# A change to a kernel

A Trainium2 kernel in raw Bass. Each change is traced through the code before it is run; then its result is given, and at the end why.

## The inputs

From the reference program:

~~~python
kernel_name = 'mk_adaln_ffn_d1_seqx_r8_fa4d2c'
_drawn_inputs = setup_inputs
def setup_inputs(seed: int=0):
    np.random.seed(seed)
    _w = jnp.asarray
    def _rec_inputs():
        import jax
        import jax.numpy as jnp
        _rk = jax.random.key(seed)
        x = -0.000125 + 0.9999 * jax.random.normal(jax.random.fold_in(_rk, 1), (128, 32, 512), jnp.float32)
        _lenS = 32 - jax.random.randint(jax.random.fold_in(_rk, 7), (128,), 0, max(1, 32 // 4) + 1, jnp.int32)
        _lenS2 = 32 - jax.random.randint(jax.random.fold_in(_rk, 8), (128,), 0, max(1, 32 // 4) + 1, jnp.int32)
        cond_128 = 0.0061147 + 1.02565 * jax.random.normal(jax.random.fold_in(_rk, 11), (128, 128), jnp.float32)
        fside_S_0 = -0.022604 + 0.987366 * jax.random.normal(jax.random.fold_in(_rk, 12), (32,), jnp.float32)
        return (x, cond_128, fside_S_0)
    x, cond_128, fside_S_0 = _rec_inputs()
    def _L0_cond_setup():
        import jax, jax.numpy as jnp
        import numpy as np
        from jax import lax
        N, C_IN, L = (32, 32, 512)
        C_OUT, K, GROUPS = (32, 9, 4)
        C_DIM, PAD, STRIDE = (128, 4, 1)
        key = jax.random.key(seed)
        k1, k2, k3, k4, k5 = jax.random.split(key, 5)
        x = jax.random.normal(k1, (N, C_IN, L), dtype=jnp.float32)
        c = jax.random.normal(k2, (N, C_DIM), dtype=jnp.float32)
        weight = jax.random.normal(k3, (C_OUT, C_IN // GROUPS, K), dtype=jnp.float32)
        c_weight = jax.random.normal(k4, (C_OUT, C_DIM), dtype=jnp.float32)
        bias = jax.random.normal(k5, (C_OUT,), dtype=jnp.float32)
        return {'x': x, 'c': c, 'weight': weight, 'c_weight': c_weight, 'bias': bias}
    _L0_cond_all = _L0_cond_setup()
    _L0_cond_in = {k: v for k, v in _L0_cond_all.items() if k in ('weight', 'c_weight')}
    del _L0_cond_all
    def _L0_ffn_setup():
        import jax, jax.numpy as jnp
        import numpy as np
        D = 512
        F = 1376
        B, S = (4, 256)
        key = jax.random.key(seed)
        k_x, k_g, k_u, k_d = jax.random.split(key, 4)
        scale = 0.02
        return {'x': jax.random.normal(k_x, (B, S, D), dtype=jnp.float32), 'W_gate': jax.random.normal(k_g, (F, D), dtype=jnp.float32) * scale, 'W_up': jax.random.normal(k_u, (F, D), dtype=jnp.float32) * scale, 'W_down': jax.random.normal(k_d, (D, F), dtype=jnp.float32) * scale}
    _L0_ffn_all = _L0_ffn_setup()
    _L0_ffn_in = {k: v for k, v in _L0_ffn_all.items() if k in ('W_gate', 'W_up', 'W_down')}
    del _L0_ffn_all
    return {'x': x, 'cond_128': cond_128, 'fside_S_0': fside_S_0, 'L0_cond_weight': _L0_cond_in['weight'], 'L0_cond_c_weight': _L0_cond_in['c_weight'], 'L0_ffn_W_gate': _L0_ffn_in['W_gate'], 'L0_ffn_W_up': _L0_ffn_in['W_up'], 'L0_ffn_W_down': _L0_ffn_in['W_down']}
def setup_inputs(seed=0):
    import zlib
    import numpy as np
    out = dict(_drawn_inputs(seed))
    spreads = {}
    factors = {}
    for name, (base, spread) in spreads.items():
        noise = np.random.default_rng([zlib.crc32(name.encode()), seed]).standard_normal(out[name].shape)
        drawn = base * np.exp(spread * noise) if base else spread * noise
        out[name] = jnp.asarray(drawn.astype(out[name].dtype))
    for name, factor in factors.items():
        out[name] = (out[name] * factor).astype(out[name].dtype)
    return out
~~~

## The kernel

This version passes the check below. Parts that the changes do not touch are left out, as marked.

~~~python
from contextlib import ExitStack
import concourse.bass as bass
from concourse import mybir
F32 = mybir.dt.float32
F32R = mybir.dt.float32r
BF16 = mybir.dt.bfloat16
ALU = mybir.AluOpType
ACT = mybir.ActivationFunctionType
P = 128
def adaln_ffn(nc, x, cond, bias, conv_w, ctx_w, w_gate, w_up, w_down, out):
    N, CH, L = x.shape
    _, CG, TAPS = conv_w.shape
    F = w_gate.shape[0]
    G = CH // CG
    PAD = TAPS // 2
    R = P // CG
    KC = L // P
    JJ = P // R
    WB = 4
    STEPS = L // R // WB
    TOK = WB * P
    OB = TOK // N
    FC = -(-F // P)
# ... lines 24 to 26 left out
    QN = HALO + R
    TB0 = (R - HALO) * CG
    ROW = L + PAD
# ... lines 30 to 56 stand in the diff
        def ps(name, shape):
            return ctx.enter_context(nc.psum_tensor(name, shape, F32))
        def sem(name):
            return ctx.enter_context(nc.semaphore(name))
# ... lines 61 to 82 stand in the diff
        res = sb("res", [P, OB, L])
        ctxb = sb("ctxb", [P, G, P])
        toep = sb("toep", [P, G, QN, CG])
        ta_hi = sb("ta_hi", [P, P], F32R)
# ... lines 87 to 89 left out
        ident = sb("ident", [P, P])
# ... lines 91 to 102 left out
        acc = ps("acc", [P, OB, L])
        gate_ps = ps("gate_ps", [P, TOK])
        up_ps = ps("up_ps", [P, TOK])
        xt_ps = ps("xt_ps", [P, WB * P])
        conv_ps = ps("conv_ps", [P, WB * P])
        small_in = sem("small_in")
        consts = sem("consts")
        setup_t = sem("setup_t")
        parts = sem("parts")
# ... lines 112 to 123 stand in the diff
        blocking = sem("blocking")
        x_blocked = sem("x_blocked")
        x_turned = sem("x_turned")
        xt_hi_done = sem("xt_hi_done")
        xt_lo_done = sem("xt_lo_done")
        t_hi_done = sem("t_hi_done")
# ... lines 130 to 136 stand in the diff
        gate_done = sem("gate_done")
        sig_done = sem("sig_done")
        silu_done = sem("silu_done")
        up_done = sem("up_done")
        g_done = sem("g_done")
        g_hi_done = sem("g_hi_done")
        g_lo_done = sem("g_lo_done")
        g_read = sem("g_read")
        y_done = sem("y_done")
# ... lines 146 to 162 stand in the diff
            return ((hi_w, hi_x), (lo_w, hi_x), (hi_w, lo_x))
        def x_place(grp, i):
            return x_first[:, i - 1] if isinstance(grp, int) and i > 0 else x_in[:]
# ... lines 166 to 193 stand in the diff
            return win
        block = ctx.enter_context(nc.Block())
        @block.sync
        def _(sp):
            def stage_chunk(grp, i):
# ... lines 199 to 235 stand in the diff
                    load_x(sp, g + 1, 0)
                store_y(2 * g)
                if conv:
                    for i in range(KC):
                        if i < KC - 1:
                            sp.wait_ge(x_blocked, STEPS * (g + 1) + 2 * i + 2)
# ... lines 242 to 250 left out
        def _(pool):
# ... lines 252 to 260 left out
            pool.affine_select(out=sel, in_=sel, compare_op=ALU.not_equal, fill=1.0, base=0,
                               pattern=[[-1, TAPS], [-TAPS, CG]], channel_multiplier=1).then_inc(consts, 1)
            def block_x(grp, k):
                if isinstance(grp, int):
# ... lines 265 to 293 stand in the diff
        @block.tensor
        def _(pe):
            def setup_transposes():
                pe.wait_ge(consts, 7)
                pe.wait_ge(small_in, 4 * LD)
# ... lines 299 to 301 left out
            def setup_products():
# ... lines 303 to 310 left out
                for g in range(G):
                    pe.matmul(conv_ps[:, g * P:(g + 1) * P], ctx_w_rep[:, g, :, :], cond_t, start=True, stop=False)
                    mm = pe.matmul(conv_ps[:, g * P:(g + 1) * P], bias_rep[:, g, :, :], ones, start=False, stop=True)
                mm.then_inc(setup_mm, 1)
            def turn_x(grp, k):
                pe.wait_ge(x_blocked, STEPS * grp + k + 1)
                if isinstance(grp, int) and k == 0:
                    pe.wait_ge(setup_c, 1)
# ... lines 319 to 325 stand in the diff
                pe.wait_ge(xt_lo_done, STEPS * grp + 1)
                if isinstance(grp, int):
                    pe.wait_ge(setup_done, 2)
                else:
                    pe.wait_ge(conv_out, CPG * grp)
                passes = split3(tb_hi, tb_lo, xt_hi, xt_lo)
                for n, (t, v) in enumerate(passes):
# ... lines 333 to 385 stand in the diff
                    if f == FC - 1 and tt < OB - 1:
                        mm.then_inc(y_done, 1)
                mm.then_inc(g_read, 1)
            setup_transposes()
            turn_x(0, 0)
            setup_products()
# ... lines 392 to 430 stand in the diff
                return act.activation(dst, src, ACT.Copy)
            def split_toep(grp):
                if isinstance(grp, int):
                    act.wait_ge(setup_done, 1)
                else:
                    act.wait_ge(conv_done, CPG * grp)
                hi(ta_hi[:], toep[:, bass.ds(grp, 1), HALO:QN, :])
                hi(tb_hi[:, TB0:P], toep[:, bass.ds(grp, 1), 0:HALO, :]).then_inc(t_hi_done, 1)
            def split_x(grp, k):
                if k >= 2:
                    act.wait_ge(conv_done, CPG * grp + k)
                elif not isinstance(grp, int):
                    act.wait_ge(conv_done, CPG * grp)
                act.wait_ge(x_turned, STEPS * grp + k + 1)
                at = (k % 2) * WB * P
                last = hi(xt_hi[:, at:at + WB * P], xt_ps[:])
                if k % 2 == 0 and k > 0:
                    last = hi(xt_hi[:, 2 * WB * P:], xt_ps[:, 0:P])
# ... lines 449 to 463 stand in the diff
                        act.wait_ge(up_done, FC * blk)
                    hi(h_hi[:, i, :], stage[:, half, i, :]).then_inc(h_hi_done, 1)
            def sigmoid(s, f, first=False):
                act.wait_ge(gate_done, s + 1)
                if not first:
# ... lines 469 to 526 stand in the diff
                return dve.tensor_tensor(dst, src, hi_part.bitcast(F32), ALU.subtract)
            def turn_small():
# ... lines 529 to 536 left out
                dve.tensor_copy(cond_t, xt_ps[:, 2 * P:3 * P])
                dve.tensor_copy(ctx_w_rep, xt_ps[:, P:P + CH].rearrange("d (g a o) -> d g a o", g=G, a=1)
                                .broadcast_to([P, G, R, CG]))
# ... lines 540 to 557 stand in the diff
                lo(tb_lo[:, TB0:P], toep[:, bass.ds(grp, 1), 0:HALO, :], tb_hi[:, TB0:P]).then_inc(t_lo_done, 1)
            def split_x(grp, k):
                dve.wait_ge(xt_hi_done, STEPS * grp + k + 1)
                at = (k % 2) * WB * P
                last = lo(xt_lo[:, at:at + WB * P], xt_ps[:], xt_hi[:, at:at + WB * P])
                if k % 2 == 0 and k > 0:
                    last = lo(xt_lo[:, 2 * WB * P:], xt_ps[:, 0:P], xt_hi[:, 2 * WB * P:])
# ... lines 565 to 586 stand in the diff
                last = dve.tensor_tensor(to[:, w0:w0 + n, :], conv_ps[:, 0:n * P].rearrange("p (w n) -> p w n", w=n),
                                         ctxb[:, bass.ds(grp, 1), :].broadcast_to([P, n, P]), ALU.add)
                if k == STEPS - 1:
                    dve.tensor_tensor(to[0:HEAD0, JJ - 1, :], conv_ps[0:HEAD0, n * P:(n + 1) * P],
                                      ctxb[0:HEAD0, bass.ds(grp, 1), :], ALU.add)
                    dve.wait_ge(conv_out, CPG * grp + 1)
                    last = dve.tensor_copy(to[HEAD0:P, JJ - 1, :], head[HEAD0:P, :])
                last.then_inc(conv_out, 1)
            def split_h(blk, half):
                for i in range(KC):
                    dve.wait_ge(h_hi_done, KC * blk + i + 1)
                    lo(h_lo[:, i, :], stage[:, half, i, :], h_hi[:, i, :]).then_inc(h_lo_done, 1)
            def silu(s, f):
                dve.wait_ge(sig_done, s + 1)
                w = width(f)
                dve.tensor_tensor(act_f[0:w, :], gate_ps[0:w, :], act_f[0:w, :], ALU.mult).then_inc(silu_done, 1)
            def gated(s, f):
                dve.wait_ge(up_done, s + 1)
                dve.wait_ge(silu_done, s + 1)
                w = width(f)
                dve.tensor_tensor(act_f[0:w, :], up_ps[0:w, :], act_f[0:w, :], ALU.mult).then_inc(g_done, 1)
            def split_g(s, f, slot):
                dve.wait_ge(g_hi_done, s + 1)
                w = width(f)
                lo(g_lo[0:w, slot, :], act_f[0:w, :], g_hi[0:w, slot, :]).then_inc(g_lo_done, 1)
            def add_residual(blk):
                for tt in range(OB):
                    dve.wait_ge(res_loaded[tt], LD * (blk + 1))
# ... lines 615 to 665 stand in the diff
    import concourse.bacc as bacc
# ... lines 667 to 669 left out
    for name in _INS:
        a = np.ascontiguousarray(inputs[name])
        arrays[f"in_{name}"] = a
        args.append(nc.dram_tensor(f"in_{name}", a.shape, mybir.dt.from_np(a.dtype), kind="ExternalInput").ap())
    args.append(nc.dram_tensor("out_y", inputs["x"].shape, F32, kind="ExternalOutput").ap())
# ... lines 675 to 677 left out
~~~

## The check

Each version is built for the chip and then run in the instruction-level simulator with its race detector on. The run must end, and the outputs must be finite and agree with the reference within bounds. A version can fail by a data race, a semaphore race, a deadlock, NaN or inf, wrong values, a read of memory that it has not written, or a refusal by the build. The simulator fills memory that was never written with NaN and refuses most reads of bytes that still belong to an earlier tile.

## Change 1, to the kernel above

~~~diff
--- before.py
+++ after.py
@@ -30,27 +30,33 @@
     assert N == P and CG == 8 and R == 16 and KC == 4 and QN % 2 == 0 and CH * CG * TAPS == conv_w.shape[0] * conv_w.shape[1] * conv_w.shape[2]
     def width(fc):
         return min(P, F - fc * P)
-    GU_LOADS = -(-FC // 2)
-    LOADS = 2 * GU_LOADS + KC
-    GU_UNITS = 2 * FC
-    D_PARTS = -(-FC // 4)
-    UNITS = GU_UNITS + KC * D_PARTS
-    UNITS_PER_STEP = 3
-    NSLOT = 6
+    GATE, UP, DOWN = range(3)
+    EC = 6
+    E = 2 * EC
+    PER_STEP = (1, 1, 1, 1, 1, 1, 1, 1)
     NPERM = 3
     PERM_AHEAD = 2
-    def unit_load(u):
-        if u < GU_UNITS:
-            return (u // FC) * GU_LOADS + (u % FC) // 2
-        return 2 * GU_LOADS + (u - GU_UNITS) // D_PARTS
-    def last_unit(load):
-        return max(u for u in range(UNITS) if unit_load(u) == load)
-    def permuter(u):
-        return ("ACT", "POOL", "ACT")[u % 3]
-    def permuted(u):
-        return sum(permuter(v) == permuter(u) for v in range(u + 1))
-    def units_of(k):
-        return range(UNITS_PER_STEP * k, min(UNITS_PER_STEP * (k + 1), UNITS))
+    NLATE = 4
+    NDOWN = 2
+    assert EC >= 3
+    def late_before_up(f):
+        return ([(DOWN, 0)] if f == 0 else []) + ([(GATE, f + 2)] if EC <= f + 2 < FC else [])
+    def late_after_up(f):
+        return ([(UP, f + 2)] if EC <= f + 2 < FC else []) + ([(DOWN, f + 1)] if f + 1 < FC else [])
+    units = [(kind, fc) for fc in range(EC) for kind in (GATE, UP)]
+    for f in range(FC):
+        units += late_before_up(f) + late_after_up(f)
+    UNITS = len(units)
+    number = {unit: n for n, unit in enumerate(units)}
+    def gu(v):
+        return (v % 2, v // 2)
+    def permuter(v):
+        return "POOL" if v >= E and v % 2 == 1 else "ACT"
+    def permuted(v):
+        return sum(permuter(w) == permuter(v) for w in range(v + 1))
+    def early_at(k):
+        first = sum(PER_STEP[:k])
+        return range(min(first, E), min(first + PER_STEP[k], E) if k < STEPS else E)
     with ExitStack() as ctx:
         def sb(name, shape, dt=F32, stack=ctx):
             return stack.enter_context(nc.sbuf_tensor(name, shape, dt))
@@ -61,22 +67,24 @@
         wgu_hi = sb("wgu_hi", [P, KC, 2, F], F32R)
         wgu_lo = sb("wgu_lo", [P, KC, 2, F], F32R)
         with ExitStack() as early:
-            w_nat = sb("w_nat", [P, NSLOT, 2, ROW], F32, early)
-            w_perm = sb("w_perm", [P, NPERM, L], F32, early)
+            w_early = sb("w_early", [P, E, ROW], F32, early)
+            perm_early = sb("perm_early", [P, NPERM, L], F32, early)
             x_first = sb("x_first", [P, KC - 1, CG, P], F32, early)
         wd_hi = sb("wd_hi", [P, FC, L], F32R)
         wd_lo = sb("wd_lo", [P, FC, L], F32R)
-        with ExitStack() as early:
-            wd_nat = sb("wd_nat", [P, KC, F], F32, early)
         h_hi = sb("h_hi", [P, KC, TOK], F32R)
         h_lo = sb("h_lo", [P, KC, TOK], F32R)
         g_hi = sb("g_hi", [P, 2, TOK], F32R)
         g_lo = sb("g_lo", [P, 2, TOK], F32R)
         stage = sb("stage", [P, 2, KC, TOK])
+        with ExitStack() as late:
+            w_late = sb("w_late", [P, NLATE, ROW], F32, late)
+            perm_late = sb("perm_late", [P, NPERM, L], F32, late)
+            down_nat = sb("down_nat", [P, NDOWN, KC, P], F32, late)
+        xt_hi = sb("xt_hi", [P, (2 * WB + 1) * P], F32R)
+        xt_lo = sb("xt_lo", [P, (2 * WB + 1) * P], F32R)
         x_in = sb("x_in", [P, CG, P])
         x_blk = sb("x_blk", [P, WB, R, CG])
-        xt_hi = sb("xt_hi", [P, (2 * WB + 1) * P], F32R)
-        xt_lo = sb("xt_lo", [P, (2 * WB + 1) * P], F32R)
         win = sb("win", [P, JJ, P])
         head = sb("head", [P, P])
         act_f = sb("act_f", [P, TOK])
@@ -112,12 +120,14 @@
         setup_c = sem("setup_c")
         setup_mm = sem("setup_mm")
         setup_done = sem("setup_done")
-        w_loaded = [sem(f"w_loaded{i}") for i in range(NSLOT)]
-        wd_loaded = [sem(f"wd_loaded{i}") for i in range(KC)]
+        w_loaded = [sem(f"w_loaded{i}") for i in range(E)]
+        late_loaded = [sem(f"late_loaded{i}") for i in range(NLATE)]
+        down_loaded = [sem(f"down_loaded{i}") for i in range(NDOWN)]
         w_wrapped = sem("w_wrapped")
         w_permuted = {e: sem(f"w_permuted_{e}") for e in ("ACT", "POOL")}
         w_turned = sem("w_turned")
         w_hi_done = sem("w_hi_done")
+        w_lo_done = sem("w_lo_done")
         acc_free = sem("acc_free")
         x_first_loaded = [sem(f"x_first_loaded{i}") for i in range(KC)]
         x_loaded = sem("x_loaded")
@@ -130,7 +140,7 @@
         t_lo_done = sem("t_lo_done")
         conv_done = sem("conv_done")
         conv_out = sem("conv_out")
-        staged = [sem(f"staged{i}") for i in range(KC)]
+        staged = [[sem(f"staged{half}_{i}") for i in range(KC)] for half in range(2)]
         h_hi_done = sem("h_hi_done")
         h_lo_done = sem("h_lo_done")
         h_read = sem("h_read")
@@ -146,17 +156,15 @@
         res_loaded = [sem(f"res_loaded{i}") for i in range(OB)]
         y_stored = [sem(f"y_stored{i}") for i in range(OB)]
         def weight_views(u, wgu, wd):
-            bank = acc[:, u % OB, :].rearrange("p (i f) -> p i f", f=P)
-            if u < GU_UNITS:
-                which, fc = u // FC, u % FC
-                w = width(fc)
-                return [(wgu[:, :, which, fc * P:fc * P + w], bank[:, :, 0:w])]
-            dq, part = (u - GU_UNITS) // D_PARTS, (u - GU_UNITS) % D_PARTS
-            f0, f1 = 4 * part, min(4 * part + 4, F // P)
-            views = [(wd[:, f0:f1, dq * P:(dq + 1) * P], bank[:, 0:f1 - f0, :])]
-            if part == D_PARTS - 1 and F % P:
-                views.append((wd[0:F % P, f1, dq * P:(dq + 1) * P], bank[0:F % P, f1 - f0, :]))
-            return views
+            kind, fc = units[u]
+            w = width(fc)
+            if u < E:
+                bank = acc[:, u % OB, :]
+            else:
+                bank = (xt_ps, conv_ps)[(u - E) % 2][:]
+            if kind == DOWN:
+                return wd[0:w, fc, :], bank[0:w, :]
+            return wgu[:, :, kind, fc * P:fc * P + w], bank.rearrange("p (i f) -> p i f", f=P)[:, :, 0:w]
         CPG = STEPS + 1
         LD = 16
         def split3(hi_w, lo_w, hi_x, lo_x):
@@ -166,28 +174,37 @@
         def load_x(eng, grp, i):
             eng.dma_start(x_place(grp, i), x[:, bass.ds(grp * CG, CG), i * P:(i + 1) * P]
                           ).then_inc(x_first_loaded[i] if isinstance(grp, int) else x_loaded, LD)
-        def copy_block(eng, grp, k):
+        def blocks(grp, k):
+            if isinstance(grp, int) and k % 2 == 1:
+                return act_f[:].rearrange("n (b r c) -> n b r c", b=WB, r=R)
+            return x_blk
+        def copy_block(copy, grp, k):
             r0 = (k % 2) * WB * R
-            eng.tensor_copy(x_blk[:], x_place(grp, k // 2)[:, :, r0:r0 + WB * R].rearrange("n c (b r) -> n b r c", r=R)
-                            ).then_inc(x_blocked, 1)
-        def permute_w(eng, copy, u):
-            n, w = unit_load(u), width(u % FC)
-            eng.wait_ge(w_wrapped, n + 1)
-            if u >= NPERM:
-                eng.wait_ge(w_turned, u - NPERM + 1)
-            copy(w_perm[0:w, u % NPERM, :].rearrange("f (i p j) -> f i p j", i=KC, p=R),
-                 w_nat[0:w, n % NSLOT, u % FC % 2, PAD:ROW].rearrange("f (i j p) -> f i p j", i=KC, p=R)
-                 ).then_inc(w_permuted[permuter(u)], 1)
-        def load_w(eng, n):
-            if n >= NSLOT:
-                eng.wait_ge(w_turned, last_unit(n - NSLOT) + 1)
-            w, j = (w_gate, w_up)[n // GU_LOADS], n % GU_LOADS
-            rows = w[2 * P * j:min(2 * P * (j + 1), F), :]
-            if rows.shape[0] == 2 * P:
-                dst, src = w_nat[:, n % NSLOT, :, 0:L], rows.rearrange("(c p) l -> p c l", p=P)
-            else:
-                dst, src = w_nat[0:rows.shape[0], n % NSLOT, 0, 0:L], rows
-            eng.dma_start(dst, src).then_inc(w_loaded[n % NSLOT], LD)
+            copy(blocks(grp, k)[:, :, :, :], x_place(grp, k // 2)[:, :, r0:r0 + WB * R]
+                 .rearrange("n c (b r) -> n b r c", r=R)).then_inc(x_blocked, 1)
+        def w_nat(v):
+            return w_early[:, v, :] if v < E else w_late[:, (v - E) % NLATE, :]
+        def w_perm(v):
+            return perm_early[:, v % NPERM, :] if v < E else perm_late[:, (v - E) % NPERM, :]
+        def permute_w(eng, copy, v):
+            w = width(v // 2)
+            eng.wait_ge(w_wrapped, v + 1)
+            if v >= E + NPERM or NPERM <= v < E:
+                eng.wait_ge(w_turned, number[gu(v - NPERM)] + 1)
+            elif v >= E:
+                eng.wait_ge(conv_done, CPG)
+            copy(w_perm(v)[0:w].rearrange("f (i p j) -> f i p j", i=KC, p=R),
+                 w_nat(v)[0:w, PAD:ROW].rearrange("f (i j p) -> f i p j", i=KC, p=R)
+                 ).then_inc(w_permuted[permuter(v)], 1)
+        def load_w(eng, v):
+            kind, fc = gu(v)
+            w = width(fc)
+            if v >= E + NLATE:
+                eng.wait_ge(w_turned, number[gu(v - NLATE)] + 1)
+            elif v == E:
+                eng.wait_ge(conv_done, CPG)
+            done = w_loaded[v] if v < E else late_loaded[(v - E) % NLATE]
+            eng.dma_start(w_nat(v)[0:w, 0:L], (w_gate, w_up)[kind][fc * P:fc * P + w, :]).then_inc(done, LD)
         def windows(grp, i):
             if isinstance(grp, int) and i in (1, 2):
                 return res[:, 2 * i - 2:2 * i, :].rearrange("p a (w n) -> p (a w) n", n=P)
@@ -199,37 +216,53 @@
                 sp.wait_ge(conv_out, CPG * grp + 2 * i + 3)
                 for o in range(CG):
                     sp.dma_start(stage[:, o // OB, i, (o % OB) * P:(o % OB + 1) * P],
-                                 windows(grp, i)[o:P:CG, :, :]).then_inc(staged[i], LD)
+                                 windows(grp, i)[o:P:CG, :, :]).then_inc(staged[o // OB][i], LD)
             def load_res(blk):
                 for tt in range(OB):
                     sp.dma_start(res[:, tt, :], x[:, bass.ds(blk * OB + tt, 1), :]).then_inc(res_loaded[tt], LD)
             def store_y(blk, last=False):
                 for tt in range(OB):
-                    sp.wait_ge(acc_free, UNITS + OB * blk + tt + 1)
+                    sp.wait_ge(acc_free, OB * blk + tt + 1)
                     sp.dma_start(out[:, bass.ds(blk * OB + tt, 1), :], res[:, tt, :]).then_inc(y_stored[tt], LD)
                 for tt in range(OB):
                     sp.wait_ge(y_stored[tt], LD * (blk + 1))
                 if not last:
                     load_res(blk + 1)
+            def load_down(fc):
+                w = width(fc)
+                if fc >= NDOWN:
+                    sp.wait_ge(w_turned, number[DOWN, fc - NDOWN] + 1)
+                sp.dma_start(down_nat[:, fc % NDOWN, :, 0:w], w_down[:, fc * P:fc * P + w].rearrange("(q d) f -> d q f", d=P)
+                             ).then_inc(down_loaded[fc % NDOWN], LD)
             sp.dma_start(conv_w_nat, conv_w.rearrange("o c k -> o (c k)")).then_inc(small_in, LD)
             sp.dma_start(ctx_w_nat, ctx_w).then_inc(small_in, LD)
             sp.dma_start(cond_nat, cond).then_inc(small_in, LD)
             sp.dma_start(bias_nat, bias.rearrange("(a o) -> a o", a=1)).then_inc(small_in, LD)
             load_x(sp, 0, 0)
-            load_w(sp, 0)
-            load_x(sp, 0, 1)
-            load_w(sp, 1)
-            load_w(sp, 2)
-            load_x(sp, 0, 2)
-            load_w(sp, 3)
-            load_x(sp, 0, 3)
-            for n in range(4, NSLOT):
-                load_w(sp, n)
+            for i in range(1, KC):
+                load_w(sp, 2 * i - 2)
+                load_w(sp, 2 * i - 1)
+                load_x(sp, 0, i)
+            for v in range(2 * KC - 2, E):
+                load_w(sp, v)
             for i in range(KC):
                 stage_chunk(0, i)
+            for v in range(E, E + NLATE):
+                load_w(sp, v)
+            for half in range(2):
+                sp.wait_ge(staged[half][KC - 1], LD * OB)
+            for fc in range(NDOWN):
+                load_down(fc)
             for i in (1, 2):
-                sp.wait_ge(staged[i], LD * CG)
+                for half in range(2):
+                    sp.wait_ge(staged[half][i], LD * OB)
             load_res(0)
+            for kind, fc in units[E:]:
+                if kind == DOWN and fc >= NDOWN:
+                    load_down(fc)
+                elif kind != DOWN and 2 * fc + kind >= E + NLATE:
+                    load_w(sp, 2 * fc + kind)
+            sp.wait_ge(w_turned, UNITS)
             def iteration(g, conv):
                 if conv:
                     sp.wait_ge(x_blocked, STEPS * (g + 1))
@@ -265,29 +298,31 @@
                     pool.wait_ge(x_first_loaded[k // 2], LD)
                 elif k % 2 == 0:
                     pool.wait_ge(x_loaded, LD * (KC * (grp - 1) + k // 2 + 1))
-                pool.wait_ge(x_turned, STEPS * grp + k)
+                if not isinstance(grp, int):
+                    pool.wait_ge(x_turned, STEPS * grp + k)
+                elif k >= 2:
+                    pool.wait_ge(x_turned, k - 1)
                 pool.sem_inc(blocking, 1)
-                copy_block(pool, grp, k)
-            def wrap_w(n):
-                pool.wait_ge(w_loaded[n % NSLOT], LD * (n // NSLOT + 1))
-                both = n % GU_LOADS < GU_LOADS - 1 or FC % 2 == 0
-                rows = P if both else width(FC - 1)
-                v = w_nat[0:rows, n % NSLOT, 0:2 if both else 1, :]
-                pool.tensor_copy(v[:, :, L:ROW], v[:, :, 0:PAD]).then_inc(w_wrapped, 1)
-            wrap_w(0)
-            for u in range(PERM_AHEAD):
-                if permuter(u) == "POOL":
-                    permute_w(pool, pool.tensor_copy, u)
-            for k in range(STEPS):
+                copy_block(pool.tensor_copy, grp, k)
+            def wrap_w(v):
+                if v < E:
+                    pool.wait_ge(w_loaded[v], LD)
+                else:
+                    pool.wait_ge(late_loaded[(v - E) % NLATE], LD * ((v - E) // NLATE + 1))
+                w = width(v // 2)
+                pool.tensor_copy(w_nat(v)[0:w, L:ROW], w_nat(v)[0:w, 0:PAD]).then_inc(w_wrapped, 1)
+            for v in range(PERM_AHEAD):
+                wrap_w(v)
+            for k in range(STEPS + 1):
                 if k < STEPS - 1:
                     block_x(0, k + 1)
-                for u in units_of(k):
-                    ahead = u + PERM_AHEAD
-                    if ahead < GU_UNITS:
-                        if unit_load(ahead) != unit_load(ahead - 1):
-                            wrap_w(unit_load(ahead))
-                        if permuter(ahead) == "POOL":
-                            permute_w(pool, pool.tensor_copy, ahead)
+                for u in early_at(k):
+                    if u + PERM_AHEAD < E:
+                        wrap_w(u + PERM_AHEAD)
+            for v in range(E, 2 * FC):
+                wrap_w(v)
+                if permuter(v) == "POOL":
+                    permute_w(pool, pool.tensor_copy, v)
             with pool.Fori(0, G - 1) as g:
                 for k in range(STEPS):
                     block_x(g + 1, k)
@@ -319,7 +354,7 @@
                 else:
                     pe.wait_ge(xt_lo_done, STEPS * grp + k)
                 for b in range(WB):
-                    mm = pe.transpose(xt_ps[:, b * P:(b + 1) * P], x_blk[:, b, :, :], ident[:])
+                    mm = pe.transpose(xt_ps[:, b * P:(b + 1) * P], blocks(grp, k)[:, b, :, :], ident[:])
                 mm.then_inc(x_turned, 1)
             def conv_head(grp):
                 pe.wait_ge(t_lo_done, grp + 1)
@@ -333,53 +368,61 @@
                     mm = pe.matmul(conv_ps[:, 0:P], t[:], v[:, 0:P], start=n == 0, stop=n == 2)
                 mm.then_inc(conv_done, 1)
             def conv_step(grp, k):
-                pe.wait_ge(xt_lo_done, STEPS * grp + min(k + 2, STEPS))
                 pe.wait_ge(conv_out, CPG * grp + k + 1)
                 at = (k % 2) * WB * P
                 for n, (t, v) in enumerate(split3(ta_hi, ta_lo, xt_hi, xt_lo)):
                     pe.matmul(conv_ps[:], t[:], v[:, at:at + WB * P], start=n == 0, stop=False)
                 cols = (WB if k < STEPS - 1 else WB - 1) * P
                 for n, (t, v) in enumerate(split3(tb_hi, tb_lo, xt_hi, xt_lo)):
+                    if n == 0:
+                        pe.wait_ge(xt_hi_done, STEPS * grp + min(k + 2, STEPS))
+                    elif n == 2:
+                        pe.wait_ge(xt_lo_done, STEPS * grp + min(k + 2, STEPS))
                     mm = pe.matmul(conv_ps[:, 0:cols], t[:], v[:, at + P:at + P + cols], start=False, stop=n == 2)
                 mm.then_inc(conv_done, 1)
             def turn_w(u):
-                n = unit_load(u)
-                if u >= OB:
-                    pe.wait_ge(acc_free, u - OB + 1)
-                if u < GU_UNITS:
-                    pe.wait_ge(w_permuted[permuter(u)], permuted(u))
-                    fc = u % FC
-                    w = width(fc)
+                kind, fc = units[u]
+                w = width(fc)
+                _, bank = weight_views(u, wgu_hi, wd_hi)
+                if u >= E + 2:
+                    pe.wait_ge(w_lo_done, u - 1)
+                elif u == E:
+                    pe.wait_ge(xt_lo_done, STEPS)
+                elif u == E + 1:
+                    pe.wait_ge(conv_out, CPG)
+                elif u >= OB:
+                    pe.wait_ge(w_lo_done, u - OB + 1)
+                if kind == DOWN:
+                    pe.wait_ge(down_loaded[fc % NDOWN], LD * (fc // NDOWN + 1))
+                    for dq in range(KC):
+                        mm = pe.transpose(bank[:, dq * P:(dq + 1) * P], down_nat[:, fc % NDOWN, dq, 0:w], ident[:])
+                else:
+                    v = 2 * fc + kind
+                    pe.wait_ge(w_permuted[permuter(v)], permuted(v))
                     for i in range(KC):
-                        mm = pe.transpose(acc[:, u % OB, i * P:i * P + w], w_perm[0:w, u % NPERM, i * P:(i + 1) * P],
-                                          ident[0:w, 0:w])
-                else:
-                    dq = n - 2 * GU_LOADS
-                    pe.wait_ge(wd_loaded[dq], LD)
-                    part = (u - GU_UNITS) % D_PARTS
-                    for s, fc in enumerate(range(4 * part, min(4 * part + 4, FC))):
-                        w = width(fc)
-                        mm = pe.transpose(acc[0:w, u % OB, s * P:(s + 1) * P], wd_nat[:, dq, fc * P:fc * P + w], ident[:])
+                        mm = pe.transpose(bank[:, i, :], w_perm(v)[0:w, i * P:(i + 1) * P], ident[0:w, 0:w])
                 mm.then_inc(w_turned, 1)
-            def product(bank, which, f, fresh_at=None, last_read=False, mark_first=False):
+            def product(bank, which, f, chunks=range(KC), fresh_at=None, last_read=False, new_w=False):
                 w = width(f)
-                for i in range(KC):
+                if new_w:
+                    pe.wait_ge(w_lo_done, number[which, f] + 1)
+                for i in chunks:
                     if fresh_at is not None:
                         pe.wait_ge(h_lo_done, fresh_at + i + 1)
                     for n, (wt, hv) in enumerate(split3(wgu_hi, wgu_lo, h_hi, h_lo)):
                         mm = pe.matmul(bank[0:w, :], wt[:, i, which, f * P:f * P + w], hv[:, i, :],
                                        start=i == 0 and n == 0, stop=i == KC - 1 and n == 2)
-                        if mark_first and i == 0 and n == 0:
-                            mm.then_inc(g_read, 1)
                     if last_read and i < KC - 1:
                         mm.then_inc(h_read, 1)
                 return mm
-            def down(t, blk, half, f):
+            def down(t, blk, half, f, new_w=False):
                 pe.wait_ge(g_lo_done, t + 1)
+                if new_w:
+                    pe.wait_ge(w_lo_done, number[DOWN, f] + 1)
                 w = width(f)
                 for tt in range(OB):
-                    if f == 0:
-                        pe.wait_ge(acc_free, UNITS - OB + OB * blk + tt + 1)
+                    if f == 0 and not new_w:
+                        pe.wait_ge(acc_free, OB * blk - OB + tt + 1)
                     at = slice(tt * P, (tt + 1) * P)
                     for n, (gs, wt) in enumerate(((g_hi, wd_hi), (g_hi, wd_lo), (g_lo, wd_hi))):
                         mm = pe.matmul(acc[:, tt, :], gs[0:w, (half * FC + f) % 2, at], wt[0:w, f, :], start=f == 0 and n == 0, stop=f == FC - 1 and n == 2)
@@ -392,39 +435,50 @@
             for k in range(STEPS):
                 if k < STEPS - 1:
                     turn_x(0, k + 1)
-                for u in units_of(k):
+                for u in early_at(k):
                     turn_w(u)
                 if k == 0:
                     conv_head(0)
                 conv_step(0, k)
-            for u in range(UNITS_PER_STEP * STEPS, UNITS):
+            for u in early_at(STEPS):
                 turn_w(u)
-            pe.wait_ge(acc_free, UNITS)
-            product(gate_ps, 0, 0, fresh_at=0).then_inc(gate_done, 1)
-            product(up_ps, 1, 0, mark_first=True).then_inc(up_done, 1)
-            def iteration(g, conv):
-                for half in range(2):
-                    blk = 2 * g + half
-                    for f in range(FC):
-                        t = blk * FC + f
-                        nf = (f + 1) % FC
-                        more = conv or half == 0 or f < FC - 1
-                        if more:
-                            pe.wait_ge(silu_done, t + 1)
-                            product(gate_ps, 0, nf, fresh_at=KC * (blk + 1) if nf == 0 else None).then_inc(gate_done, 1)
-                        if conv and half == 1 and f < STEPS:
-                            turn_x(g + 1, f)
-                        if more:
-                            pe.wait_ge(g_done, t + 1)
-                            product(up_ps, 1, nf, last_read=nf == FC - 1).then_inc(up_done, 1)
-                        if conv and half == 1 and f == 0:
-                            conv_head(g + 1)
-                        if conv and half == 1 and 1 <= f <= STEPS:
-                            conv_step(g + 1, f - 1)
-                        down(t, blk, half, f)
+            product(gate_ps, GATE, 0, range(KC - 1), fresh_at=0, new_w=True)
+            product(up_ps, UP, 0, range(KC - 1), new_w=True)
+            product(gate_ps, GATE, 0, [KC - 1], fresh_at=0).then_inc(gate_done, 1)
+            product(up_ps, UP, 0, [KC - 1]).then_inc(up_done, 1)
+            def ffn_block(g, half, conv, new_w=False):
+                blk = 2 * g + half
+                for f in range(FC):
+                    t = blk * FC + f
+                    nf = (f + 1) % FC
+                    more = conv or half == 0 or f < FC - 1
+                    if more:
+                        pe.wait_ge(silu_done, t + 1)
+                        product(gate_ps, GATE, nf, fresh_at=KC * (blk + 1) if nf == 0 else None,
+                                new_w=new_w and nf > 0).then_inc(gate_done, 1)
+                    if new_w:
+                        for unit in late_before_up(f):
+                            turn_w(number[unit])
+                    if conv and half == 1 and f == 0:
+                        pe.wait_ge(w_lo_done, UNITS)
+                    if conv and half == 1 and f < STEPS:
+                        turn_x(g + 1, f)
+                    if more:
+                        pe.wait_ge(g_done, t + 1)
+                        product(up_ps, UP, nf, last_read=nf == FC - 1, new_w=new_w and nf > 0).then_inc(up_done, 1)
+                    if new_w:
+                        for unit in late_after_up(f):
+                            turn_w(number[unit])
+                    if conv and half == 1 and f == 0:
+                        conv_head(g + 1)
+                    if conv and half == 1 and 1 <= f <= STEPS:
+                        conv_step(g + 1, f - 1)
+                    down(t, blk, half, f, new_w=new_w)
+            ffn_block(0, 0, True, new_w=True)
             with pe.Fori(0, G - 1) as g:
-                iteration(g, True)
-            iteration(G - 1, False)
+                ffn_block(g, 1, True)
+                ffn_block(g + 1, 0, True)
+            ffn_block(G - 1, 1, False)
         @block.scalar
         def _(act):
             def hi(dst, src):
@@ -449,15 +503,14 @@
                 last.then_inc(xt_hi_done, 1)
             def split_w(u):
                 act.wait_ge(w_turned, u + 1)
-                for dst, src in weight_views(u, wgu_hi, wd_hi):
-                    last = hi(dst, src)
-                last.then_inc(w_hi_done, 1)
+                dst, src = weight_views(u, wgu_hi, wd_hi)
+                hi(dst, src).then_inc(w_hi_done, 1)
             def split_h(grp, half, first=False):
                 blk = 2 * grp + half
                 for i in range(KC):
-                    act.wait_ge(staged[i], LD * CG * (grp + 1))
+                    act.wait_ge(staged[half][i], LD * OB * (grp + 1))
                     if first:
-                        act.wait_ge(w_turned, UNITS)
+                        pass
                     elif i < KC - 1:
                         act.wait_ge(h_read, (KC - 1) * (blk - 1) + i + 1)
                     else:
@@ -469,58 +522,61 @@
                     act.wait_ge(g_lo_done, s)
                 w = width(f)
                 act.activation(act_f[0:w, :], gate_ps[0:w, :], ACT.Sigmoid).then_inc(sig_done, 1)
-            def split_g(s, f, slot, first=False):
+            def split_g(s, f, slot, unused=False):
                 act.wait_ge(g_done, s + 1)
-                if not first:
-                    act.wait_ge(g_read, s)
+                if not unused:
+                    act.wait_ge(g_read, s - 1)
                 w = width(f)
                 hi(g_hi[0:w, slot, :], act_f[0:w, :]).then_inc(g_hi_done, 1)
             def weights(u):
-                ahead = u + PERM_AHEAD
-                if ahead < GU_UNITS and permuter(ahead) == "ACT":
-                    permute_w(act, hi, ahead)
+                if u + PERM_AHEAD < E:
+                    permute_w(act, hi, u + PERM_AHEAD)
                 split_w(u)
-                for n in range(NSLOT, 2 * GU_LOADS):
-                    if last_unit(n - NSLOT) == u:
-                        load_w(act, n)
-                        if n == 2 * GU_LOADS - 1:
-                            for dq in range(KC):
-                                act.dma_start(wd_nat[:, dq, :], w_down[dq * P:(dq + 1) * P, :]).then_inc(wd_loaded[dq], LD)
             act.wait_ge(consts, 7)
             act.activation(head[0:1, 0:1], ones[0:1, 0:1], ACT.Sigmoid)
+            act.wait_ge(x_first_loaded[0], LD)
+            copy_block(hi, 0, 0)
             split_x(0, 0)
-            for u in range(PERM_AHEAD):
-                if permuter(u) == "ACT":
-                    permute_w(act, hi, u)
+            for v in range(PERM_AHEAD):
+                permute_w(act, hi, v)
             split_toep(0)
             for k in range(STEPS):
                 if k < STEPS - 1:
                     split_x(0, k + 1)
-                for u in units_of(k):
+                for u in early_at(k):
                     weights(u)
-            for u in range(UNITS_PER_STEP * STEPS, UNITS):
+            for u in early_at(STEPS):
                 weights(u)
             split_h(0, 0, first=True)
             sigmoid(0, 0, first=True)
-            split_g(0, 0, 0, first=True)
-            def iteration(g, conv):
-                for half in range(2):
-                    for f in range(FC):
-                        s, nf = (2 * g + half) * FC + f + 1, (f + 1) % FC
-                        if conv or half == 0 or f < FC - 1:
-                            sigmoid(s, nf)
-                            if conv and half == 0 and f == 0:
-                                split_toep(g + 1)
-                            if conv and half == 1 and f < STEPS:
-                                split_x(g + 1, f)
-                            if nf == FC - 1 and half == 0:
-                                split_h(g, 1)
-                            if nf == FC - 1 and half == 1 and conv:
-                                split_h(g + 1, 0)
-                            split_g(s, nf, (half * FC + f + 1) % 2)
+            split_g(0, 0, 0, unused=True)
+            def ffn_block(g, half, conv, new_w=False):
+                for f in range(FC):
+                    s, nf = (2 * g + half) * FC + f + 1, (f + 1) % FC
+                    if conv or half == 0 or f < FC - 1:
+                        sigmoid(s, nf)
+                        if new_w:
+                            for unit in late_before_up(f):
+                                split_w(number[unit])
+                        if conv and half == 1 and f == 0:
+                            split_toep(g + 1)
+                        if conv and half == 1 and f < STEPS:
+                            split_x(g + 1, f)
+                        if nf == FC - 1 and half == 0:
+                            split_h(g, 1)
+                        if nf == FC - 1 and half == 1 and conv:
+                            split_h(g + 1, 0)
+                        split_g(s, nf, (half * FC + f + 1) % 2, unused=new_w and f == 0)
+                        if new_w:
+                            for unit in late_after_up(f):
+                                split_w(number[unit])
+                            if EC <= f + 3 < FC:
+                                permute_w(act, hi, 2 * (f + 3))
+            ffn_block(0, 0, True, new_w=True)
             with act.Fori(0, G - 1) as g:
-                iteration(g, True)
-            iteration(G - 1, False)
+                ffn_block(g, 1, True)
+                ffn_block(g + 1, 0, True)
+            ffn_block(G - 1, 1, False)
         @block.vector
         def _(dve):
             def lo(dst, src, hi_part):
@@ -540,18 +596,19 @@
                 dve.wait_ge(small_in, 4 * LD)
                 dve.tensor_copy(bias_rep, bias_nat.rearrange("d (g a o) -> d g a o", g=G, a=1)
                                 .broadcast_to([1, G, R, CG])).then_inc(setup_c, 1)
-            def finish_setup():
+            def read_toep():
                 dve.wait_ge(setup_mm, 1)
                 for n, bank in enumerate((gate_ps, up_ps)):
                     q0 = n * (QN // 2)
                     last = dve.tensor_copy(toep[:, :, q0:q0 + QN // 2, :],
                                            bank[:, 0:QN // 2 * CH].rearrange("p (q g o) -> p g q o", g=G, o=CG))
                 last.then_inc(setup_done, 1)
+            def read_ctx():
                 dve.wait_ge(setup_mm, 2)
                 dve.tensor_copy(ctxb[:].rearrange("p g n -> p (g n)"), conv_ps[:]).then_inc(setup_done, 1)
             def split_toep(grp):
                 if isinstance(grp, int):
-                    dve.wait_ge(setup_done, 2)
+                    dve.wait_ge(setup_done, 1)
                 dve.wait_ge(t_hi_done, grp + 1)
                 lo(ta_lo[:].rearrange("p (q o) -> p q o", o=CG), toep[:, bass.ds(grp, 1), HALO:QN, :],
                    ta_hi[:].rearrange("p (q o) -> p q o", o=CG))
@@ -565,22 +622,25 @@
                 last.then_inc(xt_lo_done, 1)
             def split_w(u):
                 dve.wait_ge(w_hi_done, u + 1)
-                for (dst, src), (hi_part, _) in zip(weight_views(u, wgu_lo, wd_lo), weight_views(u, wgu_hi, wd_hi)):
-                    last = lo(dst, src, hi_part)
-                last.then_inc(acc_free, 1)
+                dst, src = weight_views(u, wgu_lo, wd_lo)
+                hi_part, _ = weight_views(u, wgu_hi, wd_hi)
+                lo(dst, src, hi_part).then_inc(w_lo_done, 1)
             def read_head(grp):
+                if isinstance(grp, int):
+                    dve.wait_ge(setup_done, 2)
                 dve.wait_ge(conv_done, CPG * grp + 1)
                 dve.tensor_tensor(head[HEAD0:P, :], conv_ps[HEAD0:P, 0:P], ctxb[HEAD0:P, bass.ds(grp, 1), :],
                                   ALU.add).then_inc(conv_out, 1)
             def read_conv(grp, k):
                 i = k // 2
-                if k % 2 == 0 and isinstance(grp, int):
-                    if i == KC - 1:
-                        dve.wait_ge(staged[0], LD * CG)
-                elif k % 2 == 0 and i > 0:
-                    dve.wait_ge(staged[i - 1], LD * CG * (grp + 1))
-                elif k % 2 == 0:
-                    dve.wait_ge(staged[KC - 1], LD * CG * grp)
+                for half in range(2):
+                    if k % 2 == 0 and isinstance(grp, int):
+                        if i == KC - 1:
+                            dve.wait_ge(staged[half][0], LD * OB)
+                    elif k % 2 == 0 and i > 0:
+                        dve.wait_ge(staged[half][i - 1], LD * OB * (grp + 1))
+                    elif k % 2 == 0:
+                        dve.wait_ge(staged[half][KC - 1], LD * OB * grp)
                 dve.wait_ge(conv_done, CPG * grp + k + 2)
                 to = windows(grp, i)
                 w0, n = (k % 2) * WB, WB if k < STEPS - 1 else WB - 1
@@ -615,51 +675,57 @@
                     if tt < OB - 1:
                         dve.wait_ge(y_done, (OB - 1) * blk + tt + 1)
                     else:
-                        dve.wait_ge(g_read, FC * (blk + 1) + 1)
+                        dve.wait_ge(g_read, FC * (blk + 1))
                     dve.tensor_tensor(res[:, tt, :], acc[:, tt, :], res[:, tt, :], ALU.add).then_inc(acc_free, 1)
-            dve.wait_ge(x_first_loaded[0], LD)
-            copy_block(dve, 0, 0)
             turn_small()
             split_x(0, 0)
-            finish_setup()
+            read_toep()
             split_toep(0)
+            read_ctx()
             for k in range(STEPS):
                 if k < STEPS - 1:
                     split_x(0, k + 1)
-                for u in units_of(k):
+                for u in early_at(k):
                     split_w(u)
                 if k == 0:
                     read_head(0)
                 read_conv(0, k)
-            for u in range(UNITS_PER_STEP * STEPS, UNITS):
+            for u in early_at(STEPS):
                 split_w(u)
             split_h(0, 0)
             silu(0, 0)
             gated(0, 0)
             split_g(0, 0, 0)
-            def iteration(g, conv):
-                for half in range(2):
-                    blk = 2 * g + half
-                    for f in range(FC):
-                        s, nf = blk * FC + f + 1, (f + 1) % FC
-                        if conv or half == 0 or f < FC - 1:
-                            silu(s, nf)
-                            if conv and half == 0 and f == 0:
-                                split_toep(g + 1)
-                            if conv and half == 1 and f < STEPS:
-                                split_x(g + 1, f)
-                            if nf == FC - 1 and (half == 0 or conv):
-                                split_h(blk + 1, 1 - half)
-                            gated(s, nf)
-                            if conv and half == 1 and f == 0:
-                                read_head(g + 1)
-                            if conv and half == 1 and 1 <= f <= STEPS:
-                                read_conv(g + 1, f - 1)
-                            split_g(s, nf, (half * FC + f + 1) % 2)
-                    add_residual(blk)
+            def ffn_block(g, half, conv, new_w=False):
+                blk = 2 * g + half
+                for f in range(FC):
+                    s, nf = blk * FC + f + 1, (f + 1) % FC
+                    if conv or half == 0 or f < FC - 1:
+                        silu(s, nf)
+                        if new_w:
+                            for unit in late_before_up(f):
+                                split_w(number[unit])
+                        if conv and half == 1 and f == 0:
+                            split_toep(g + 1)
+                        if conv and half == 1 and f < STEPS:
+                            split_x(g + 1, f)
+                        if nf == FC - 1 and (half == 0 or conv):
+                            split_h(blk + 1, 1 - half)
+                        gated(s, nf)
+                        if conv and half == 1 and f == 0:
+                            read_head(g + 1)
+                        if conv and half == 1 and 1 <= f <= STEPS:
+                            read_conv(g + 1, f - 1)
+                        split_g(s, nf, (half * FC + f + 1) % 2)
+                        if new_w:
+                            for unit in late_after_up(f):
+                                split_w(number[unit])
+                add_residual(blk)
+            ffn_block(0, 0, True, new_w=True)
             with dve.Fori(0, G - 1) as g:
-                iteration(g, True)
-            iteration(G - 1, False)
+                ffn_block(g, 1, True)
+                ffn_block(g + 1, 0, True)
+            ffn_block(G - 1, 1, False)
 _INS = ["x", "cond_128", "fside_S_0", "L0_cond_weight", "L0_cond_c_weight", "L0_ffn_W_gate", "L0_ffn_W_up", "L0_ffn_W_down"]
 def kernel(**inputs):
     import numpy as np
~~~

### Trace

1. The diff in order.
   - Constants: units become (kind, fc) pairs, E=12 early and the rest late. `permuter` gives Pool only late odd v.
   - SBUF: `w_early`, `perm_early` and `x_first` lie under `wd_*`. `w_late`, `perm_late` and `down_nat` lie under `xt_*`, `x_in`, `x_blk` and `win`.
   - Semaphores: per-unit loads, `w_lo_done`, `staged[half][i]`.
   - `weight_views`: late units use `xt_ps`/`conv_ps`.
   - `blocks`: odd k of group 0 goes to `act_f`. Block 0 of `x_blocked` moves from DVE to ACT, and Pool's `x_turned` wait is loosened.
   - SP: late and down loads, a wait for `w_turned`.
   - PE: split waits in `conv_step`, late `turn_w`, chunked first products, `ffn_block`.
   - ACT and DVE follow; `g_read` loses its first mark.

2. Units. FC=11, STEPS=8, CPG=9. Early: 12. Late: f=0 gives DOWN 0 and DOWN 1; f=1..3 give DOWN 2..4; f=4..8 give GATE f+2, UP f+2, DOWN f+1 each, from GATE 6, UP 6, DOWN 5 at f=4 to GATE 10, UP 10, DOWN 9 at f=8; f=9 gives DOWN 10. That is 21 late, UNITS=33. `early_at(0..7)` gives units 0..7 and `early_at(8)` gives 8..11. PE, ACT and DVE all walk this same order, so `w_turned`, `w_hi_done` and `w_lo_done` count consistently.

3. Early overlay. `w_early` 12·516·4=24768, `perm_early` 6144, `x_first` 12288: 43200 bytes, below the 45056 of the two `wd` tensors. Can `wd_hi` be written while an early buffer is still read? The first write is `split_w(12)` behind `act.wait_ge(w_turned, u + 1)`, after all twelve permuted units and all eight x blocks were turned. The overlay is ordered.

4. Late overlay. `w_late` 8256, `perm_late` 6144, `down_nat` 4096. They end at 18496, inside `xt_hi`, `xt_lo`, `x_in`, `x_blk` and `win`, which end at 19456. `load_w(12)` waits `conv_done` 9, and v=13..15 follow it in SP's program. `permute_w` for 12, 13 and 14 also waits `conv_done` 9. `down_nat` waits for `staged[half][3]` ≥ 64. On return, `sp.wait_ge(w_turned, UNITS)` precedes the next `load_x`, and Pool's `block_x(1, 0)` waits on that load. No overlap stays open.

5. Late rings. `load_w(16)` needs `number[gu(12)]`, GATE 6, turned in trip f=4. ACT permutes v=16 at the end of f=5, needing Pool's wrap 16, which follows Pool's permute 15, which needs GATE 6 turned. v=18 at f=6 needs UP 7, turned at f=5. `load_down(5)` needs DOWN 3 from f=2. These dependencies point backwards in the trips, so no cycle appears.

6. PSUM. Unit 12 takes `xt_ps` after `xt_lo_done` 8; unit 13 takes `conv_ps` after `conv_out` 9; unit u≥14 waits `w_lo_done` u−1, that is, unit u−2 read. Group 1 starts `turn_x` after `pe.wait_ge(w_lo_done, UNITS)`. In block 0 the first `down` waits `w_lo_done` 13, which includes all early reads of `acc`; block 1 waits `acc_free` 1..4. Transposes of width 96 write `bank[:, i, :]` limited to 0:96, and DOWN writes `bank[0:w]`. Shapes agree.

7. `g_read`. It now counts finished `down` calls. Slot s%2 was last used by s−2, so s−1 finished calls suffice: `act.wait_ge(g_read, s - 1)`. The two `unused` cases are s=0 and s=1. `add_residual` waits 11·(blk+1), matching.

8. `conv_step`. Step k=0 starts ta products on block 0, covered by `conv_head`'s `xt_lo_done` 1; step k later relies on the previous step's lo wait for k+1. The tb products wait hi for pass 0 and lo for pass 2. Every operand is covered.

9. `x_blocked` has two incrementing engines for group 0: ACT's `copy_block(hi, 0, 0)` and Pool's `copy_block(pool.tensor_copy, 0, 1)` onward. What orders Pool's first increment after ACT's? Formerly `pool.wait_ge(x_turned, STEPS * grp + k)` made k=1 wait for the turn of block 0, hence after the block 0 increment. Now the wait is under `elif k >= 2`, so k=1 has none.

10. Pool's path to that increment in the printed lines: constants, `wrap_w(0)` and `wrap_w(1)` on `w_loaded[0]` and `w_loaded[1]`, then `x_first_loaded[0]`, `sem_inc(blocking, 1)`, copy into `act_f`. ACT's path: `consts` 7, a Sigmoid, `x_first_loaded[0]`, copy into `x_blk`. Neither waits on the other; the loads come from SP's DMAs. Part of Pool's constant setup is left out, but nothing ACT signals before its first copy is printed either.

11. The waiter: `turn_x(0, 0)` does `pe.wait_ge(x_blocked, STEPS * grp + k + 1)`, value 1. If Pool finishes block 1 first, the value 1 comes from Pool and PE transposes `x_blk` before ACT wrote it. `setup_c` comes from DVE's `turn_small` and does not cover ACT's copy. The Trainium skill's architecture page says engines run in parallel and synchronise only through semaphores, so both increments can meet this wait.

12. Do later blocks close again? k=2 on Pool waits `x_turned` 1, and `turn_x(0, 1)` waits value 2, which needs both increments. Only the wait for 1 is ambiguous. The buffers themselves (`x_blk`, `act_f`) are reused after the turn of k−2, so the loosened bound is right for memory but not for the shared count.

13. Weighing. In usual timing Pool has two weight loads and wraps before its copy, so ACT probably increments first and values would come out right. The missing order is nevertheless fixed in the program, and the check looks for it. The same gap leaves PE's read of `x_blk` unordered with ACT's write, a data race as second reading, but the cause is a wait for 1 that two unordered increments can meet. Deadlock, overlay and PSUM suspicions closed. The forecast is a semaphore race on `x_blocked` at `turn_x(0, 0)`.

Verdict before the run: it fails with a semaphore race (chance of passing: 12 in 100).

### Result

The version failed with a semaphore race.

~~~text
SemaphoreRace: Pool (I-410) increments semaphore 138:x_blocked from 1 to 2 and is not ordered after PE (I-569)'s wait for it >= 1, which can be met by Activation (I-3017) (incremented it to 1) and also by this update: on hardware the wait may pass after either.
~~~

## Trying a fix

Steps 9 to 11 found this: Activation (I-3017) is `copy_block(hi, 0, 0)`, Pool (I-410) the k=1 copy, and PE (I-569) the wait for 1 in `turn_x(0, 0)`. Pool's increment needs an order after Activation's, which a wait on `x_blocked` supplies without restoring the turn of block 0.

~~~diff
--- before.py
+++ after.py
@@ -303,4 +303,6 @@
                 elif k >= 2:
                     pool.wait_ge(x_turned, k - 1)
+                elif k == 1:
+                    pool.wait_ge(x_blocked, 1)
                 pool.sem_inc(blocking, 1)
                 copy_block(pool.tensor_copy, grp, k)
~~~

Pool can raise `x_blocked` to 2 only after Activation has raised it to 1, so PE's wait for 1 implies a written `x_blk`. Activation's copy needs constants and a load, neither of which depends on Pool's block 1, so no cycle appears. No count changes. The remaining risk is a second fault hidden by the first, likely only in lines left out, such as an earlier use of `act_f`. Chance of passing: 83 in 100.

The patched version passed the check.

The run confirms that the added wait removes the race and that no second fault fails this check; the patched version was not run on a chip. It cures the fault. Pool's block 1 copy can no longer overlap ACT's block 0 copy; the looser waits from k=2 on stay. The remark on left-out lines was a guess.

## Why change 1 failed

The message gives the rule: an increment that a wait did not count must not be able to meet it. Such an increment is safe when it is ordered after the wait, or after the increments that the wait counted. Two incrementers alone are no fault: before the change DVE and Pool shared `x_blocked`, and `pool.wait_ge(x_turned, STEPS * grp + k)` put Pool's k=1 copy after the turn of block 0, hence after PE's wait.

The result on the chip could be wrong (not run): engines synchronise only through semaphores, as the Trainium skill's architecture page says, so with Pool first PE could transpose `x_blk` before ACT has written it.

The trace in hindsight. The forecast was right; steps 9 to 11 decided it.

Step 12 is false in "value 2, which needs both increments". If Pool's k=1 supplies 1, `turn_x(0, 0)` can pass, `x_turned` becomes 1, and Pool's k=2 can raise the count to 2 without ACT. "Only the wait for 1 is ambiguous" falls with it.

The second reading in step 13, PE's unordered read of `x_blk`, is closed in the patched version too: ACT's increment must come first. Its pass also settles the overlay, PSUM and deadlock doubts of steps 3 to 8, for the simulator only.

Step 10 noted that part of Pool's setup is left out; the message confirms that nothing there orders the pair. Its "Neither waits on the other" is too broad: Pool's printed `affine_select` increments `consts`, which ACT waits for at 7. That wait can only put Pool's setup before ACT's copy; it does not put Pool's copy after it, so the conclusion stands.

To carry over. When several engines increment one counting semaphore and a wait that ordered them is loosened or removed, check for each wait that every increment it does not count is ordered after that wait or after the increments it counts. That the buffers no longer collide does not settle this.
